# A change to a kernel

A Trainium2 kernel in raw Bass. Each change is traced through the code before it is run; then its result is given, and at the end why.

## The inputs

From the reference program:

~~~python
kernel_name = 'mk_hybrid_d4_jaxref_r8_c849c6'
~~~

The reference program's inputs, by name, type and shape:

~~~text
L0_attn_a_x: float32 [2, 1024, 128]
L0_attn_a_Wq: float32 [128, 128]
L0_attn_a_bq: float32 [128]
L0_attn_a_Wk: float32 [128, 128]
L0_attn_a_bk: float32 [128]
L0_attn_a_Wv: float32 [128, 128]
L0_attn_a_bv: float32 [128]
L0_attn_a_Wo: float32 [128, 128]
L0_attn_a_bo: float32 [128]
L0_attn_b_Wq: float32 [128, 128]
L0_attn_b_Wk: float32 [128, 32]
L0_attn_b_Wv: float32 [128, 32]
L0_attn_b_Wo: float32 [128, 128]
L0_ffn_w1: float32 [128, 512]
L0_ffn_b1: float32 [512]
L0_ffn_w2: float32 [512, 128]
L0_ffn_b2: float32 [128]
L1_attn_a_ln1_w: float32 [128]
L1_attn_a_ln1_b: float32 [128]
L1_attn_a_conv_w: float32 [128, 1, 4]
L1_attn_a_conv_b: float32 [128]
L1_attn_a_qk_w: float32 [128, 128]
L1_attn_a_v_w: float32 [128, 128]
L1_attn_a_g_w: float32 [128, 128]
L1_attn_a_g_b: float32 [128]
L1_attn_a_o_w: float32 [128, 128]
L1_attn_a_onorm_w: float32 [128]
L1_attn_a_onorm_b: float32 [128]
L1_attn_a_gamma_attn: float32 [16, 1, 1]
L1_attn_a_ln2_w: float32 [128]
L1_attn_a_ln2_b: float32 [128]
L1_attn_a_gate_w: float32 [512, 128]
L1_attn_a_up_w: float32 [512, 128]
L1_attn_a_down_w: float32 [128, 512]
L1_attn_a_gamma1: float32 [128]
L1_attn_a_gamma2: float32 [128]
L1_attn_b_Wq: float32 [128, 128]
L1_attn_b_bq: float32 [128]
L1_attn_b_Wk: float32 [128, 128]
L1_attn_b_bk: float32 [128]
L1_attn_b_Wv: float32 [128, 128]
L1_attn_b_bv: float32 [128]
L1_attn_b_Wo: float32 [128, 128]
L1_attn_b_bo: float32 [128]
L1_ffn_wqkv: float32 [2, 128, 1536]
L1_ffn_q_scale: float32 [2, 64]
L1_ffn_k_scale: float32 [2, 64]
L1_ffn_wo: float32 [2, 512, 128]
L1_ffn_ln_g: float32 [2, 128]
L1_ffn_ln_b: float32 [2, 128]
L1_ffn_w1: float32 [2, 128, 682]
L1_ffn_b1: float32 [2, 682]
L1_ffn_w2: float32 [2, 341, 128]
L1_ffn_b2: float32 [2, 128]
L2_attn_a_Wq: float32 [128, 128]
L2_attn_a_bq: float32 [128]
L2_attn_a_Wk: float32 [128, 128]
L2_attn_a_bk: float32 [128]
L2_attn_a_Wv: float32 [128, 128]
L2_attn_a_bv: float32 [128]
L2_attn_a_Wo: float32 [128, 128]
L2_attn_a_bo: float32 [128]
L2_attn_b_ln_g: float32 [128]
L2_attn_b_ln_b: float32 [128]
L2_attn_b_sq_w: float32 [128, 128]
L2_attn_b_sq_b: float32 [128]
L2_attn_b_srw_w: float32 [128, 128]
L2_attn_b_srw_b: float32 [128]
L2_attn_b_res_scale: float32 [1]
L2_attn_b_in_proj_w: float32 [128, 512]
L2_attn_b_conv_w: float32 [256, 4]
L2_attn_b_conv_b: float32 [256]
L2_attn_b_x_proj_w: float32 [256, 40]
L2_attn_b_dt_w: float32 [8, 256]
L2_attn_b_dt_b: float32 [256]
L2_attn_b_A_log: float32 [256, 16]
L2_attn_b_D: float32 [256]
L2_attn_b_out_proj_w: float32 [256, 128]
L2_ffn_W_fc: float32 [512, 128]
L2_ffn_ln_w: float32 [512]
L2_ffn_ln_b: float32 [512]
L2_ffn_W_proj: float32 [128, 512]
L3_attn_a_Wq: float32 [8, 128, 128]
L3_attn_a_bq: float32 [8, 128]
L3_attn_a_Wk: float32 [8, 128, 128]
L3_attn_a_bk: float32 [8, 128]
L3_attn_a_Wv: float32 [8, 128, 128]
L3_attn_a_bv: float32 [8, 128]
L3_attn_a_Wo: float32 [8, 128, 128]
L3_attn_a_bo: float32 [8, 128]
L3_attn_a_g1: float32 [8, 128]
L3_attn_a_be1: float32 [8, 128]
L3_attn_a_g2: float32 [8, 128]
L3_attn_a_be2: float32 [8, 128]
L3_attn_a_W1: float32 [8, 128, 512]
L3_attn_a_c1: float32 [8, 512]
L3_attn_a_W2: float32 [8, 512, 128]
L3_attn_a_c2: float32 [8, 128]
L3_attn_a_gf: float32 [128]
L3_attn_a_bef: float32 [128]
L3_attn_b_theta_log: float32 [64]
L3_attn_b_nu_log: float32 [64]
L3_attn_b_gamma_log: float32 [64]
L3_attn_b_B_re: float32 [64, 128]
L3_attn_b_B_im: float32 [64, 128]
L3_attn_b_C_re: float32 [128, 64]
L3_attn_b_C_im: float32 [128, 64]
L3_attn_b_D: float32 [128]
L3_ffn_ln1_scale: float32 [128]
L3_ffn_ln1_shift: float32 [128]
L3_ffn_wq: float32 [128, 128]
L3_ffn_wk: float32 [128, 128]
L3_ffn_wv: float32 [128, 128]
L3_ffn_wo: float32 [128, 128]
L3_ffn_bo: float32 [128]
L3_ffn_ln2_scale: float32 [128]
L3_ffn_ln2_shift: float32 [128]
L3_ffn_gate_w: float32 [128, 8]
L3_ffn_w1: float32 [8, 128, 256]
L3_ffn_w2: float32 [8, 128, 256]
L3_ffn_w3: float32 [8, 256, 128]
~~~

## The kernel

This version passes the check below. Parts that the changes do not touch are left out, as marked.

~~~python
import numpy as np
import concourse.bass as bass
from concourse import mybir
from contextlib import ExitStack
F32 = mybir.dt.float32
BF16 = mybir.dt.bfloat16
I32 = mybir.dt.int32
ACT = mybir.ActivationFunctionType
ALU = mybir.AluOpType
AX = mybir.AxisListType
PLAN = ["L0a", "L0f", "L0b", "L0f", "L1a", "L1f0", "L1f1", "L1b", "L1f0", "L1f1", "L2a", "L2f", "L2m", "L2f",
        "L3a0", "L3a1", "L3a2", "L3a3", "L3a4", "L3a5", "L3a6", "L3a7", "L3f", "L3l", "L3f"]
# ... lines 13 to 59 left out
def xpos_tables():
    half = np.arange(0, 64, 2, dtype=np.float32)
# ... lines 62 to 66 left out
    scale = base[None, :] ** power[:, None]
# ... lines 68 to 89 left out
def layout(sec, i):
# ... lines 91 to 114 left out
    if sec in ("L1f0", "L1f1"):
# ... lines 116 to 124 left out
        def b1():
# ... lines 126 to 197 left out
    def up(self, key=None, by=1):
        self.line = self.flags.line_of(self.name)
        self.line[1] += by
        self.at[key] = self.newest()
        return (self.line[0], by)
    def also(self, key):
        self.at[key] = self.newest()
    def on(self, key):
        return (None, 0) if COUNTING[0] else self.at[key]
    def newest(self):
        return (self.line[0], self.line[1])
# ... lines 209 to 233 left out
    def wait_ge(self, sem, value):
        if self.seen.get(id(sem), 0) < value:
            self.seen[id(sem)] = value
            self.e.wait_ge(sem, value)
# ... lines 238 to 244 left out
def attention_order(causal):
# ... lines 246 to 267 left out
    def maxima(until, now):
        nonlocal issued, n
        while n < len(pairs) and issued + wide(pairs[n]) / 2 <= until:
            k, i, rr, k0 = pairs[n]
# ... lines 272 to 280 left out
    rest = [x[0] for x in waiting]
# ... lines 282 to 305 left out
def program(nc, plan, wall, half, pad, xin, out):
    where, _ = places(plan)
    ctx = ExitStack()
    with ctx:
# ... lines 310 to 315 left out
        AR = sb("AR", 12 * 2048 + 1024)
        H16 = ctx.enter_context(nc.sbuf_tensor("H16", [128, 1320], BF16))
        TP = sb("TP", 8 * 512)
# ... lines 319 to 323 left out
        PS = ctx.enter_context(nc.psum_tensor("PS", [128, 4096], F32))
        F = Flags(nc, ctx)
# ... lines 326 to 329 left out
        free = {}
        order = {causal: attention_order(causal) for causal in (False, True)}
        units_of = {causal: attention_units(causal) for causal in (False, True)}
        def bank(k, n=512):
            return PS[:, 512 * k:512 * k + n]
        def slot(k, n=512):
            return TP[:, 512 * k:512 * k + n]
        def big(k, n=1):
            return AR[:, 2048 * k:2048 * (k + n)]
# ... lines 339 to 343 left out
        cs = lambda c: slice(512 * c, 512 * c + 512)
        ts_ = lambda t: slice(128 * t, 128 * t + 128)
# ... lines 346 to 354 left out
        def mm(e, o, *pairs):
            for n, (l, r) in enumerate(pairs):
                t = e.matmul(o, l, r, start=(n == 0), stop=(n == len(pairs) - 1))
            return t
        def stt(e, o, a, s, b, f1, f2):
            return e.scalar_tensor_tensor(out=o, in0=a, scalar=s, in1=b, op0=f1, op1=f2)
        def copy(e, o, i):
            return e.activation(o, i, ACT.Copy, scale=1.0)
# ... lines 363 to 426 left out
        ALL = range(4)
# ... lines 428 to 446 left out
        def stacked(e, w, v, f, n=16):
            split = thirds(f, n)
            rest = f[:, 352:352 + 4 * n].rearrange("p (i n) -> p i n", i=4)
# ... lines 450 to 743 left out
        def split_dve(e, w, k, n, parts, c, f, bias):
            rest = slot(5 + n % 3)
# ... lines 746 to 773 left out
        def attention_pe(e, w, s, V, vhead, causal, wo, added):
            units = units_of[causal]
            for kind, n, *args in order[causal]:
                if kind == "max":
                    k, i, rr, k0 = args
# ... lines 779 to 898 left out
        def attention_dve(e, w, s, causal, add):
            for kind, n, *args in order[causal]:
                if kind == "max":
                    k, i, rr, k0 = args
# ... lines 903 to 1074 left out
        def glu_pe(e, w, k, n, ready, gate, up, down, m_all, banks, added):
            at, h = glu_places(m_all, banks)
            for c in range(5):
# ... lines 1078 to 1088 left out
                if c >= 1:
# ... lines 1090 to 1092 left out
                    mm(e, bank(b), *[(down[:, ts_(m)], slot(h[c - 1, m])) for m in range(m_all)]).then_inc(*F.glu_down.up((k, c - 1)))
                    free[b] = added(c - 1)
                yield
        def glu_act(e, w, k, f, bias, m_all, banks):
            at, h = glu_places(m_all, banks)
            for c in ALL:
                for m in range(m_all):
# ... lines 1100 to 1103 left out
                    if bias is None:
                        e.activation(slot(h[c, m]), bank(at["gate", c, m]), f).then_inc(*F.glu_bent.up((k, c, m)))
                    else:
                        e.activation(slot(h[c, m]), bank(at["gate", c, m]), f, bias=bias[:, m:m + 1]).then_inc(*F.glu_bent.up((k, c, m)))
                yield
        def glu_dve(e, w, k, bias, m_all, banks, add):
            at, h = glu_places(m_all, banks)
            for c in range(5):
                if c < 4:
                    for m in range(m_all):
# ... lines 1114 to 1118 left out
                        else:
                            stt(e, hh, p, bias[:, m:m + 1], hh, ALU.add, ALU.mult).then_inc(*F.glu_h.up((k, c, m)))
# ... lines 1121 to 1124 left out
        def l1a_pe(e, w, s, W):
# ... lines 1126 to 1147 left out
            for c in ALL:
                w.wait_ge(*F.conv_parts.on((s, c)))
                w.wait_ge(*free[c])
                turned(e, bank(c), slot(4 + c)).then_inc(*F.conv_turned.up((s, c)))
            for c in ALL:
                w.wait_ge(*F.conv_rows.on((s, c)))
                mm(e, bank(c), (H["EXP8"], turned_rows(slot(4 + c)))).then_inc(*F.conv_wide.up((s, c)))
# ... lines 1155 to 1163 left out
        def l1a_act(e, w, s, W):
            n, xc, v, g, h = big(0), big(3), big(6), big(7), big(11)
            drain(ln_act(e, w, (s, 1), h, ALL, LA, LB, W("ln1_w"), W("ln1_b")))
            for c in (1, 3):
                w.wait_ge(*F.ln_out.on(((s, 1), c)))
                copy(e, HP[:, c // 2, 515:1027], h[:, cs(c)]).then_inc(*F.conv_in_act.up((s, c)))
            w.wait_ge(*F.conv_zero.on(s))
            for c in ALL:
                w.wait_ge(*F.conv_qk.on((s, c)))
                e.activation(slot(c), bank(c), ACT.Square).then_inc(*F.conv_k_squared.up((s, c)))
                copy(e, KPAD[:, c // 2, 1 + 512 * (c % 2):513 + 512 * (c % 2)], bank(c)).then_inc(*F.conv_k.up((s, c)))
            for c in ALL:
                w.wait_ge(*F.conv_g.on((s, c)))
                e.activation(g[:, cs(c)], bank(4 + c), ACT.Sigmoid, bias=W("g_b")).then_inc(*F.conv_gate.up((s, c)))
            w.wait_ge(*F.conv_norm_max.on((s, 3)))
            rsqrt_act(e, w, s, SM[:, 0:256], slot(0, 256))
            for c in ALL:
                w.wait_ge(*F.conv_v.on((s, c)))
                copy(e, v[:, cs(c)], bank(4 + c)).then_inc(*F.conv_v_copied.up((s, c)))
            for c in ALL:
                w.wait_ge(*F.conv_turned.on((s, c)))
                copy(e, turned_rows(slot(4 + c)), bank(c)[0:48, :]).then_inc(*F.conv_rows.up((s, c)))
            for c in ALL:
                w.wait_ge(*F.conv_o.on((s, c)))
                copy(e, xc[:, cs(c)], bank(4 + c)).then_inc(*F.conv_o_copied.up((s, c)))
            drain(ln_act(e, w, (s, 2), h, ALL, LA, LB, W("onorm_w"), W("onorm_b")))
            drain(ln_act(e, w, (s, 3), n, ALL, LA, LB, W("ln2_w"), W("ln2_b")))
            drain(glu_act(e, w, s, ACT.Silu, None, 4, LATE))
        def l1a_dve(e, w, s, W):
# ... lines 1193 to 1206 left out
            for b in range(2):
# ... lines 1208 to 1210 left out
                e.tensor_scalar(o, HP[:, b, 3:1027], W("cw")[:, 3:4], W("conv_b"), ALU.mult, ALU.add).then_inc(*F.dve_step.up())
# ... lines 1212 to 1220 left out
            for c in ALL:
                stacked(e, w, SM[:, 64 * c:64 * c + 64], slot(4 + c)).then_inc(*F.conv_parts.up((s, c)))
# ... lines 1223 to 1227 left out
            for b in range(2):
                t_ = slice(1024 * b, 1024 * b + 1024)
                if b == 0:
                    w.wait_ge(*F.conv_gate.on((s, 1)))
                    w.wait_ge(*F.conv_v_copied.on((s, 1)))
                    e.tensor_tensor(s1[:, t_], v[:, t_], g[:, t_], ALU.mult).then_inc(*F.dve_step.up())
                    w.wait_ge(*F.dve_step.newest())
                    e.tensor_tensor(s1[:, t_], s1[:, t_], dec, ALU.mult).then_inc(*F.conv_decayed.up((s, 0)))
                w.wait_ge(*F.conv_decayed1.on(s) if b else F.conv_decayed.on((s, 0)))
                w.wait_ge(*F.conv_k_unit.on((s, 2 * b + 1)))
                e.tensor_tensor(v[:, t_], KPAD[:, b, 0:1024], W("rot"), ALU.add).then_inc(*F.dve_step.up())
                w.wait_ge(*F.dve_step.newest())
                e.tensor_tensor(s1[:, t_], s1[:, t_], v[:, t_], ALU.mult).then_inc(*F.dve_step.up())
                w.wait_ge(*F.dve_step.newest())
                e.tensor_tensor_scan(v[:, t_], C("ONE")[:, 0:1].to_broadcast([128, 1024]), s1[:, t_], 0.0, ALU.mult, ALU.add).then_inc(*F.dve_step.up())
                w.wait_ge(*F.dve_step.newest())
                w.wait_ge(*F.conv_rdecay.on(s))
                e.tensor_tensor(v[:, t_], v[:, t_], rdec, ALU.mult).then_inc(*F.dve_step.up())
                w.wait_ge(*F.dve_step.newest())
                e.tensor_tensor(v[:, t_], v[:, t_], KPAD[:, b, 1:1025], ALU.mult).then_inc(*F.conv_mixed.up((s, b)))
            drain(ln_dve(e, w, (s, 2), ALL, LA))
            for c in ALL:
                w.wait_ge(*F.ln_out.on(((s, 2), c)))
                stt(e, x1[:, cs(c)], h[:, cs(c)], W("gamma1"), n[:, cs(c)], ALU.mult, ALU.add).then_inc(*F.conv_x1.up((s, c)))
            drain(ln_dve(e, w, (s, 3), ALL, LA))
            def add(e, w, c, p):
                stt(e, x1[:, cs(c)], p, W("gamma2"), x1[:, cs(c)], ALU.mult, ALU.add).then_inc(*F.conv_x2.up((s, c)))
# ... lines 1255 to 1285 left out
        PROJ = [("q", "sq", "sqs", "tqc", "tqs", QH), ("k", "sk", "sks", "tkc", "tks", KH)]
        ITEMS = [(r, z) for z in (1, 0) for r in range(4)]
# ... lines 1288 to 1329 left out
        def shift_act(e, w, k, src, ready, c):
            w.wait_ge(*ready)
            copy(e, big(1)[0:64, cs(c)], src[0:64, cs(c)]).then_inc(*F.half_copied.up(k))
# ... lines 1333 to 1344 left out
        def l1f_pe(e, w, s, W0):
# ... lines 1346 to 1407 left out
            def scores(u, g):
                c, r, i = unit(u)
                z, sv, top, P = c % 2, score_at(u), c % 2 == 0 and i == 0, slice(64 * g, 64 * g + 64)
# ... lines 1411 to 1417 left out
            def values(u, part):
                c, r, i = unit(u)
                tb, tile = PTR[u % 3], 4 * (c % 2) + i
                for g in range(2):
                    d, o = slice(128 * r + 64 * g, 128 * r + 64 * g + 64), bank(3)[64 * g:64 * g + 64, ts_(i)]
# ... lines 1423 to 1474 left out
        def l1f_act(e, w, s, W0):
# ... lines 1476 to 1479 left out
            for u in SLOTS:
# ... lines 1481 to 1483 left out
                if 0 <= u < UNITS:
# ... lines 1485 to 1490 left out
                    for z in range(2):
                        t = e.activation(pw[:, z, :], sv[:, z, :], ACT.Exp, bias=nm[:, 2 + z:3 + z], scale=rq[:, z:z + 1], accum_out=nm[:, 4 + z:5 + z])
                    t.then_inc(*F.win_exp.up((s, u)))
                if 0 <= u - 4 < UNITS and u % 4 == 3:
# ... lines 1495 to 1498 left out
                    copy(e, OB[:, r, :], bank(3)).then_inc(*F.win_o.up((s, g, r)))
                for x in first + second:
                    name, g, j = x
                    if name == "a":
# ... lines 1503 to 1507 left out
                        copy(e, RAW[j % 2], bank(at[x])).then_inc(*F.head_raw.up((s, g, j)))
                        e.activation(slot(j % 4), bank(at[x]), ACT.Square).then_inc(*F.head_squared.up((s, g, j)))
                    if name == "v":
# ... lines 1511 to 1513 left out
                        copy(e, VH[:, 4 * (g % 2) + j, :], bank(at[x])).then_inc(*F.head_v_copied.up((s, g, j)))
                    if name == "turn":
                        w.wait_ge(*F.head_turned.on((s, g)))
                        copy(e, turned_rows(PARTS[g % 2], 8), bank(at[x])[0:24, :]).then_inc(*F.head_rows.up((s, g)))
                    if name == "back":
                        drain(norm[g])
                    if name == "gate":
# ... lines 1521 to 1523 left out
                        e.activation(GH[j], bank(at[x]), ACT.Gelu, bias=W(g)("b1")[:, 3 + j:4 + j]).then_inc(*F.geglu_bent.up((s, g, j)))
# ... lines 1525 to 1529 left out
        def l1f_dve(e, w, s, W0):
# ... lines 1531 to 1535 left out
            def gated(items):
                for name, g, j in items:
                    if name == "up":
                        w.wait_ge(*F.geglu_up.on((s, g, j)))
                        w.wait_ge(*F.geglu_bent.on((s, g, j)))
                        stt(e, GH[j], bank(at[name, g, j]), W(g)("b1")[:, j:j + 1], GH[j], ALU.add, ALU.mult).then_inc(*F.geglu_h.up((s, g, j)))
            for u in SLOTS:
# ... lines 1543 to 1557 left out
                for item in first + second:
                    name, g, j = item
                    c = g % 4
                    if name == "a":
                        r, z = ITEMS[j]
                        _, scale, _, table, _, dst = PROJ[z]
                        w.wait_ge(*F.head_squared.on((s, g, j)))
                        stt(e, dst[:, r, g % 2, :], bank(at[item]), W(g)(scale), W(g)(table)[:, cs(g % 2)], ALU.mult, ALU.mult).then_inc(*F.head_cos.up((s, g, j)))
# ... lines 1566 to 1584 left out
                    if name == "down":
                        done = F.geglu_x
                        w.wait_ge(*F.geglu_down.on((s, g)))
                        stt(e, x[:, cs(c)], bank(at[item]), W(g)("b2"), x1[:, cs(c)], ALU.add, ALU.add).then_inc(*done.up((s + g // 4, c)))
                        if g < 4:
                            shift_dve(e, w, (s, 0, g + 4), x, done.on((s, g)), c)
                for name, g, j in l1f_dense(u - 2)[0] if u > -15 else []:
                    if name == "a":
                        _, _, scale, _, table, _ = PROJ[ITEMS[j][1]]
                        w.wait_ge(*swap_in[j % 4].on((s, g, j)))
                        stt(e, slot(4 + j % 4), slot(4 + j % 4), W(g)(scale), W(g)(table)[:, cs(g % 2)], ALU.mult, ALU.mult).then_inc(*F.head_sin.up((s, g, j)))
# ... lines 1596 to 1614 left out
        def l1f_pool(e, w, s, W0):
            for u in SLOTS:
# ... lines 1617 to 1621 left out
                for name, g, j in l1f_dense(u - 2)[0] if u > -15 else []:
                    if name == "a":
# ... lines 1624 to 1626 left out
                        e.tensor_tensor(d, d, slot(4 + j % 4), ALU.add).then_inc(*F.head_sum.up((s, g, j)))
# ... lines 1628 to 1643 left out
        def l1f_sp(e, w, s):
            for g in range(8):
# ... lines 1646 to 1649 left out
                for j in range(8):
                    done, into = swap_in[j % 4], slot(4 + j % 4)
# ... lines 1652 to 1656 left out
        PROB = [AR[:, 4 * 2048 + 1024 * i:4 * 2048 + 1024 * i + 1024] for i in range(3)]
        PROBT = [AR[:, 6 * 2048 + 1024 * i:6 * 2048 + 1024 * i + 1024] for i in range(2)]
        VL = big(3).rearrange("p (t n) -> p t n", n=128)
        ROWS = [(b, i) for b in range(2) for i in range(8)]
        def l2a_pe(e, w, s, W):
            n, q, kk = big(0), big(1), big(2)
            for side, wn in enumerate(("wq", "wk")):
# ... lines 1664 to 1705 left out
        def l2a_act(e, w, s, W):
            n, q, kk = big(0), big(1), big(2)
            for side, (bn, dst) in enumerate((("bq", q), ("bk", kk))):
                for c in ALL:
                    w.wait_ge(*F.one_qk.on((s, side, c)))
                    e.activation(dst[:, cs(c)], bank(4 * (1 - side) + c), ACT.Identity, bias=W(bn)).then_inc(*F.one_qk_copied.up((s, side, c)))
            for i in range(16):
                w.wait_ge(*F.one_v.on((s, i)))
                copy(e, VL[:, i, :], bank(LATE[i % 8], 128)).then_inc(*F.one_v_copied.up((s, i)))
            sc = float(np.float32(128.0) ** np.float32(-0.5))
            for u in range(len(ROWS) + 2):
                if u < len(ROWS):
# ... lines 1718 to 1722 left out
                    e.activation(PROB[u % 3][:, 0:wide], PS[:, 512 * ks:512 * ks + wide], ACT.Exp, bias=SM[:, 60 + u:61 + u], scale=sc,
                                 accum_out=SM[:, 80 + u:81 + u]).then_inc(*F.one_exp.up((s, u)))
                if 1 <= u <= len(ROWS):
# ... lines 1726 to 1729 left out
                    copy(e, PROBT[(u - 1) % 2][:, 0:wide], PS[:, 2048:2048 + wide]).then_inc(*F.one_pt.up((s, u - 1)))
                if u >= 2:
                    b, i = ROWS[u - 2]
                    w.wait_ge(*F.one_pv.on((s, u - 2)))
                    copy(e, n[:, ts_(8 * b + i)], bank(6 + u % 2, 128)).then_inc(*F.one_out.up((s, u - 2)))
        def l2a_dve(e, w, s, W):
            sc = float(np.float32(128.0) ** np.float32(-0.5))
            for u, (b, i) in enumerate(ROWS):
# ... lines 1738 to 1764 left out
        def l2f_pe(e, w, s, W):
# ... lines 1766 to 1772 left out
            for c, step in l2f_skew():
# ... lines 1774 to 1788 left out
                if step == 2:
                    w.wait_ge(*F.wide_squared.on((s, c, 3)))
                    w.wait_ge(*free[k])
                    for i in range(4):
                        t = mm(e, bank(k)[:, i:i + 1], *[(slot(4 * (c % 2) + m)[:, ts_(i)], C("AVG")[:, 0:1]) for m in range(4)])
# ... lines 1794 to 1810 left out
        def l2f_act(e, w, s, W):
            at = l2f_banks()
            for c, step in l2f_skew():
                if step == 0:
                    for m in range(4):
                        w.wait_ge(*F.wide_up.on((s, c, m)))
                        e.activation(HM[:, m, cs(c)], bank(at["up", c, m]), ACT.Gelu, bias=0.0).then_inc(*F.wide_gelu.up((s, c, m)))
                if step == 1:
                    w.wait_ge(*F.wide_mean.on((s, c)))
                    e.activation(mean_slot(c), bank(at[1, c]), ACT.Copy, scale=0.25).then_inc(*F.wide_mean_copied.up((s, c)))
                    for m in range(4):
# ... lines 1822 to 1824 left out
                        e.activation(slot(4 * (c % 2) + m), HM[:, m, cs(c)], ACT.Square).then_inc(*F.wide_squared.up((s, c, m)))
                if step == 3:
                    for m in range(4):
                        w.wait_ge(*F.wide_scaled.on((s, c, m)))
                        e.activation(HM[:, m, cs(c)], HM[:, m, cs(c)], ACT.Identity, bias=W("b")[:, m:m + 1]).then_inc(*F.wide_shifted.up((s, c, m)))
        def l2f_dve(e, w, s, W):
            at = l2f_banks()
            for z, name in enumerate(("wf", "wp")):
# ... lines 1833 to 1840 left out
                e.tensor_scalar(slot(4 + z), W(name), gm, None, ALU.is_gt)
                w.wait_ge(*F.dve_step.newest())
                e.tensor_scalar(slot(6 + z), W(name), ng, None, ALU.is_lt).then_inc(*F.dve_step.up())
                w.wait_ge(*F.dve_step.newest())
                e.tensor_tensor(WQ[name], slot(4 + z), slot(6 + z), ALU.subtract).then_inc(*F.ternary.up((s, z)))
            for c, step in l2f_skew():
                if step == 1:
                    w.wait_ge(*F.wide_mean_copied.on((s, c)))
                    for m in (0, 2):
                        e.tensor_tensor(HM[:, m, cs(c)], HM[:, m, cs(c)], mean_slot(c), ALU.subtract).then_inc(*F.wide_centred.up((s, c, m)))
# ... lines 1851 to 1853 left out
                if step == 3:
                    w.wait_ge(*F.wide_spread.on((s, c)))
                    for m in range(4):
# ... lines 1857 to 1859 left out
                        stt(e, hm, hm, W("w")[:, m:m + 1], bank(at[3, c]), ALU.mult, ALU.mult).then_inc(*F.wide_scaled.up((s, c, m)))
# ... lines 1861 to 1863 left out
        def l2f_pool(e, w, s, W):
            for c, step in l2f_skew():
                if step == 1:
                    w.wait_ge(*F.wide_mean_copied.on((s, c)))
                    for m in (1, 3):
                        e.tensor_tensor(HM[:, m, cs(c)], HM[:, m, cs(c)], mean_slot(c), ALU.subtract).then_inc(*F.wide_centred_pool.up((s, c, m)))
                if step == 2:
                    w.wait_ge(*F.wide_eps.on((s, c)))
                    v = SV[:, 16 + 4 * c:20 + 4 * c]
                    e.tensor_tensor(v, v, C("MHALF")[:, 0:4], ALU.pow).then_inc(*F.wide_rstd.up((s, c)))
        UP = AR[:, 2 * 2048:2 * 2048 + 4 * 1027].rearrange("p (d b t) -> p d b t", d=2, b=2)
        MZ = AR[:, 5 * 2048:7 * 2048].rearrange("p (d t) -> p d t", d=2)
        MU = AR[:, 7 * 2048:9 * 2048].rearrange("p (d t) -> p d t", d=2)
        MD = AR[:, 9 * 2048:11 * 2048].rearrange("p (d t) -> p d t", d=2)
        DU = AR[:, 2 * 2048:4 * 2048].rearrange("p (d t) -> p d t", d=2)
# ... lines 1879 to 1885 stand in the diff
        BS = [big(1)[:, 0:1024], big(1)[:, 1024:2048]]
        PB_, PC_ = PS[:, 0:1024], PS[:, 1024:2048]
        MY = PS[:, 3072:4096]
        STEPS = [(b, d, j) for b in range(2) for d in range(2) for j in range(16)]
        def l2m_pe(e, w, s, W):
            n, h, y = big(0), big(1), big(1)
            drain(ln_pe(e, w, (s, 1), n, lambda c: [F.ln_out.on((s, c))], ALL, LA, LB))
            for c in ALL:
                w.wait_ge(*F.ln_out.on(((s, 1), c)))
# ... lines 1895 to 1922 stand in the diff
                if 0 <= k < len(STEPS):
                    b, d, j = STEPS[k]
                    w.wait_ge(*free[2])
                    w.wait_ge(*free[3])
                    for o in range(2):
                        t = mm(e, PC_[:, cs(o)], (H["J32"][:, 16 + j:17 + j].to_broadcast([96, 128]), BC[0:96, 1024 * b + 512 * o:1024 * b + 512 * o + 512]))
                    t.then_inc(*F.ssm_c.up((s, k)))
                    free[2] = free[3] = F.ssm_hc.on((s, k))
                if k + 2 < len(STEPS):
# ... lines 1932 to 1934 left out
                    for o in range(2):
                        t = mm(e, PB_[:, cs(o)], (H["J32"][:, j:j + 1].to_broadcast([96, 128]), BC[0:96, 1024 * b + 512 * o:1024 * b + 512 * o + 512]))
                    t.then_inc(*F.ssm_b.up((s, k + 2)))
                    free[0] = free[1] = F.ssm_b_copied.on((s, k + 2))
                if k >= 1:
# ... lines 1940 to 1944 left out
                    for o in range(2):
                        t = e.matmul(MY[:, cs(o)], C("I"), DB[(k - 1) % 4][:, cs(o)], start=(j == 0), stop=(j == 15))
                    t.then_inc(*F.ssm_y.up((s, k - 1)))
                    if j == 15:
                        free[6] = free[7] = F.ssm_y_added.on((s, b, d))
            free[4] = free[5] = F.ssm_scan.on((s, len(STEPS) - 1))
            for c in ALL:
# ... lines 1952 to 1954 left out
                mm(e, bank(c), *[(W("out")[:, ts_(d)], MZ[:, d, cs(c)]) for d in range(2)]).then_inc(*F.ssm_out.up((s, c)))
                free[c] = F.ssm_out_copied.on((s, c))
            for c in ALL:
                w.wait_ge(*F.ssm_out_copied.on((s, c)))
                w.wait_ge(*free[4 + c])
                mm(e, bank(4 + c), (W("srw_w"), y[:, cs(c)])).then_inc(*F.ssm_srw.up((s, c)))
                free[4 + c] = F.ssm_squared.on((s, c))
        def l2m_act(e, w, s, W):
# ... lines 1963 to 2008 stand in the diff
                                 scale=MA[:, 16 * d + j:16 * d + j + 1]).then_inc(*F.ssm_da.up((s, k)))
                if k + 2 < len(STEPS):
                    if k >= 0:
                        w.wait_ge(*F.ssm_bu.on((s, k)))
                    w.wait_ge(*F.ssm_b.on((s, k + 2)))
                    copy(e, BS[k % 2], PB_).then_inc(*F.ssm_b_copied.up((s, k + 2)))
            for c in ALL:
                w.wait_ge(*F.ssm_out.on((s, c)))
                copy(e, y[:, cs(c)], bank(c)).then_inc(*F.ssm_out_copied.up((s, c)))
        def l2m_dve(e, w, s, W):
            n, h, y = big(0), big(1), big(1)
            w.wait_ge(*F.ssm_a.on(s))
            e.tensor_scalar(MA, MA, -1.0, None, ALU.mult).then_inc(*F.ssm_a_negated.up(s))
            drain(ln_dve(e, w, (s, 1), ALL, LA))
            for c in ALL:
                w.wait_ge(*F.ssm_sq.on((s, c)))
                stt(e, h[:, cs(c)], bank(4 + c), W("sq_b"), h[:, cs(c)], ALU.add, ALU.add).then_inc(*F.ssm_h.up((s, c)))
            w.wait_ge(*F.ssm_zero.on(s))
            for b in range(2):
# ... lines 2028 to 2053 stand in the diff
                w.wait_ge(*F.ssm_bu.on((s, k)))
                e.tensor_tensor_scan(hs, DA, db, 0.0, ALU.mult, ALU.add).then_inc(*F.ssm_scan.up((s, k)))
                w.wait_ge(*F.ssm_scan.on((s, k)))
                w.wait_ge(*F.ssm_c.on((s, k)))
# ... lines 2058 to 2065 stand in the diff
            for c in ALL:
                w.wait_ge(*F.ssm_srw.on((s, c)))
                w.wait_ge(*F.ssm_out_copied.on((s, c)))
                stt(e, y[:, cs(c)], bank(4 + c), W("srw_b"), y[:, cs(c)], ALU.add, ALU.mult).then_inc(*F.ssm_squared.up((s, c)))
                w.wait_ge(*F.ssm_squared.on((s, c)))
                stt(e, y[:, cs(c)], y[:, cs(c)], W("rs"), n[:, cs(c)], ALU.mult, ALU.add).then_inc(*F.ssm_end.up((s, c)))
        def l2m_pool(e, w, s, W):
            w.wait_ge(*x_ready(s - 1, 3))
# ... lines 2074 to 2088 stand in the diff
            for c in ALL:
                w.wait_ge(*F.ssm_end.on((s, c)))
                e.tensor_tensor(X[:, cs(c)], X[:, cs(c)], big(1)[:, cs(c)], ALU.add).then_inc(*x_done[c].up(s))
        def stream(z):
            chunks = range(2 * z, 2 * z + 2)
            banks = list(range(4 * z, 4 * z + 4))
            own = list(range(8 * z, 8 * z + 8))
            return chunks, banks, own, dict(zip(chunks, banks[0:2])), dict(zip(chunks, banks[2:4])), dict(zip(chunks, own[0:2]))
        def interleave(runs):
# ... lines 2098 to 2105 left out
        def layers_pe(e, w, s0, z):
            chunks, banks, own, A, B, sq = stream(z)
            h, r1, h1, r2 = big(0), big(6), big(7), big(8)
            yield from ln_pe(e, w, (s0, "in"), X, lambda c: [x_ready(s0 - 1, c)], chunks, A, B, sq)
            for l in range(8):
# ... lines 2111 to 2113 left out
                yield from ln_pe(e, w, (k, "a"), r1, lambda c: [F.la_sum.on((k, c))], chunks, A, B, sq)
                yield from mlp_pe(e, w, k, h1, normal((k, "a")), W("w1"), W("w2"), chunks, banks, own, lambda c: F.mlp_sum.on((k, c)))
                yield from ln_pe(e, w, (k, "b"), r2, lambda c: [F.mlp_sum.on((k, c))], chunks, A, B, sq)
            yield from ln_pe(e, w, (s0, "out"), h, lambda c: [F.ln_out.on(((s0 + 7, "b"), c))], chunks, A, B, sq)
        def layers_act(e, w, s0, z):
            chunks, banks, own, A, B, sq = stream(z)
            h, r1, h1, r2 = big(0), big(6), big(7), big(8)
# ... lines 2121 to 2128 left out
            yield from ln_act(e, w, (s0, "out"), r1, chunks, A, B, W("gf"), W("bef"), sq)
        def layers_dve(e, w, s0, z):
            chunks, banks, own, A, B, sq = stream(z)
            h, r1, h1, r2 = big(0), big(6), big(7), big(8)
            yield from ln_dve(e, w, (s0, "in"), chunks, A, sq)
            for l in range(8):
                k, W = s0 + l, weights(s0 + l)
                w.wait_ge(*w_in[k % 2].on(k))
                def mid(e, w, c, p):
                    stt(e, r1[:, cs(c)], p, W("bo"), h[:, cs(c)], ALU.add, ALU.add).then_inc(*F.la_sum.up((k, c)))
                def end(e, w, c, p):
                    stt(e, r2[:, cs(c)], p, W("c2"), h1[:, cs(c)], ALU.add, ALU.add).then_inc(*F.mlp_sum.up((k, c)))
# ... lines 2141 to 2169 left out
        HB = [AR[:, 6 * 2048 + 512 * i:6 * 2048 + 512 * i + 512] for i in range(8)]
        WB = [AR[:, 8 * 2048 + 512 * i:8 * 2048 + 512 * i + 512] for i in range(4)]
# ... lines 2172 to 2177 left out
        def l3f_pe(e, w, s, W):
# ... lines 2179 to 2197 left out
            for u in range(len(MOE) + 1):
                if u < len(MOE):
# ... lines 2200 to 2204 left out
                    for m in range(2):
                        o = slice(256 * x + 128 * m, 256 * x + 128 * m + 128)
# ... lines 2207 to 2224 left out
        def l3f_act(e, w, s, W):
# ... lines 2226 to 2230 left out
            copy(e, SC, bank(4, 128).rearrange("p (t e) -> p t e", e=8)).then_inc(*F.moe_gate_copied.up(s))
            w.wait_ge(*F.moe_gate_low.on(s))
            e.activation(SC, SC, ACT.Exp, bias=0.0, scale=1.0).then_inc(*F.moe_gate_exp.up(s))
            for c in ALL:
                w.wait_ge(*F.moe_weight_turned.on((s, c)))
                copy(e, WT[0:24, cs(c)], bank(c)[0:24, :]).then_inc(*F.moe_weight_rows.up((s, c)))
            g = 0
            for u in range(len(MOE)):
# ... lines 2239 to 2242 left out
                copy(e, WB[u % 4], bank(k)).then_inc(*F.moe_weight_copied.up((s, u)))
                for m in range(2):
# ... lines 2245 to 2248 left out
                    e.activation(HB[(2 * u + m) % 8], bank(k), ACT.Silu).then_inc(*F.moe_silu.up((s, u, m)))
        def l3f_dve(e, w, s, W):
            n, h, hm, x1 = big(0), big(10), big(3), big(0)
            drain(ln_dve(e, w, (s, 1), ALL, LA))
            def mid(e, w, c, p):
                stt(e, x1[:, cs(c)], p, W("bo"), n[:, cs(c)], ALU.add, ALU.add).then_inc(*F.moe_x1.up((s, c)))
# ... lines 2255 to 2274 left out
            e.tensor_tensor(SC, SC, wide, ALU.subtract).then_inc(*F.moe_gate_low.up(s))
# ... lines 2276 to 2299 left out
        def l3f_pool(e, w, s, W):
# ... lines 2301 to 2303 left out
            for u, (c, x) in enumerate(MOE):
# ... lines 2305 to 2337 left out
        def l3l_dve(e, w, s, W):
# ... lines 2339 to 2345 left out
            for o, off in ((5, 0.0), (6, 0.25)):
# ... lines 2347 to 2350 left out
                e.tensor_scalar(lru(7), lru(7), MAGIC, None, ALU.subtract).then_inc(*F.dve_step.up())
                w.wait_ge(*F.dve_step.newest())
                stt(e, lru(o), lru(7), -HI, lru(0), ALU.mult, ALU.add).then_inc(*F.dve_step.up())
                w.wait_ge(*F.dve_step.newest())
                stt(e, lru(o), lru(7), -LO, lru(o), ALU.mult, ALU.add).then_inc(*F.dve_step.up())
# ... lines 2356 to 2362 left out
            while wide < 1024:
# ... lines 2364 to 2366 left out
                stt(e, TC[:, wide:2 * wide], TC[:, 0:wide], cn, z[:, 0:wide], ALU.mult, ALU.subtract)
                e.tensor_scalar(z[:, 1024:1024 + wide], TS_[:, 0:wide], cn, None, ALU.mult).then_inc(*F.dve_step.up())
                w.wait_ge(*F.dve_step.newest())
                stt(e, TS_[:, wide:2 * wide], TC[:, 0:wide], sn, z[:, 1024:1024 + wide], ALU.mult, ALU.add).then_inc(*F.dve_step.up())
# ... lines 2371 to 2373 left out
            for c in ALL:
                pos, k = cs(c % 2), (2 * c + 4) % 8
                w.wait_ge(*F.lru_b.on((s, c)))
                stt(e, v[:, cs(c)], bank(k), lru(3), TC[:, pos], ALU.mult, ALU.mult).then_inc(*F.lru_cos.up((s, c)))
                w.wait_ge(*F.lru_bs.on((s, c)))
                stt(e, z[:, cs(c)], bank(k + 1), lru(4), TS_[:, pos], ALU.mult, ALU.mult).then_inc(*F.lru_sin.up((s, c)))
            w.wait_ge(*F.lru_lambda.on(s))
            for b in range(2):
                t_ = slice(1024 * b, 1024 * b + 1024)
                w.wait_ge(*F.lru_in.on((s, 2 * b + 1)))
                e.tensor_tensor_scan(g[:, t_], lru(2).to_broadcast([128, 1024]), v[:, t_], 0.0, ALU.mult, ALU.add).then_inc(*F.dve_step.up())
                w.wait_ge(*F.dve_step.newest())
                stt(e, v[:, t_], g[:, t_], C("SGN"), TC, ALU.mult, ALU.mult)
                stt(e, g[:, t_], g[:, t_], -1.0, TS_, ALU.mult, ALU.mult).then_inc(*F.lru_back.up((s, b)))
                for c in (2 * b, 2 * b + 1):
                    w.wait_ge(*F.lru_out.on((s, c)))
                    stt(e, n[:, cs(c)], n[:, cs(c)], W("D"), bank(4 + c), ALU.mult, ALU.add).then_inc(*F.lru_y.up((s, c)))
# ... lines 2391 to 2412 left out
        def preamble(w):
            w.wait_ge(*F.consts_in.on("half"))
            w.wait_ge(*F.x_in.on("x"))
        def sp_main(e):
# ... lines 2417 to 2419 left out
            e.dma_start(H16[:, :], half[:, :]).then_inc(*F.consts_in.up("half", 16))
            e.dma_start(X[:, :], xin[:, :]).then_inc(*F.x_in.up("x", 16))
            load(e, 0)
            for s, sec in enumerate(plan):
# ... lines 2424 to 2442 left out
        def pe_main(e):
# ... lines 2444 to 2449 left out
            for s, sec in enumerate(plan):
# ... lines 2451 to 2456 left out
        def act_main(e):
# ... lines 2458 to 2461 left out
            for s, sec in enumerate(plan):
# ... lines 2463 to 2468 left out
        def dve_main(e):
# ... lines 2470 to 2473 left out
            for s, sec in enumerate(plan):
# ... lines 2475 to 2480 left out
        def pool_main(e):
# ... lines 2482 to 2486 left out
            for s, sec in enumerate(plan):
# ... lines 2488 to 2514 left out
def kernel(**inputs):
# ... lines 2516 to 2526 left out
    half = np.concatenate([a for _, a in consts], 1).astype(ml_dtypes.bfloat16)
# ... lines 2528 to 2531 left out
    ah = nc.dram_tensor("half", half.shape, BF16, kind="ExternalInput").ap()
# ... lines 2533 to 2536 left out
    r = _run(nc, [{"wall": wall, "half": half, "pad": pad, "x_in": x}], core_ids=[0])
    return r.results[0]["x_out"].reshape(128, 2, 1024).transpose(1, 2, 0)
~~~

## The check

Each version is built for the chip and then run in the instruction-level simulator with its race detector on. The run must end, and the outputs must be finite and agree with the reference within bounds. A version can fail by a data race, a semaphore race, a deadlock, NaN or inf, wrong values, a read of memory that it has not written, or a refusal by the build. The simulator fills memory that was never written with NaN and refuses most reads of bytes that still belong to an earlier tile. The race detector takes semaphore waits and drains, with what follows from them, as order. Queue order serves between TensorE's matmuls and transposes, except in the row-tile case below; on another engine it does not order a compute instruction's write after an earlier compute instruction's read, whatever the distance. It also counts as data races, when nothing orders them, two engines on one PSUM bank and 32-partition quadrant, reads included; two matmuls from different row tiles of one tiling mode into one bank and quadrant; and two Pool instructions in which different Q7 cores both read or both write the same 16 partitions, the cores being counted from each operand's start partition. A wait on an engine's compute instruction covers its earlier compute instructions. Most reads of SBUF or PSUM bytes last written under another tensor's name are refused, padding included.

## Change 1, to the kernel above

~~~diff
--- before.py
+++ after.py
@@ -1879,7 +1879,13 @@
         BC = big(11).bitcast(BF16)
         MA = SM[:, 128:160]
         DTB = big(1)[0:8, :]
-        SOFT = [(slot(3), slot(4), slot(5)), (slot(6), slot(7), AR[:, 24576:25088])]
+        SOFT = [big(4), TP[:, 0:2048]]
+        LOW = [(slot(4 + c % 2)[0:32, :], slot(6)[0:32, 256 * (c % 2):256 * (c % 2) + 256].bitcast(BF16)) for c in range(4)]
+        IN = [(c, d) for c in range(4) for d in range(2)] + [(c, d) for c in range(4) for d in range(2, 4)]
+        def soft(c, d):
+            return SOFT[c // 2][:, 1024 * d + 512 * (c % 2):1024 * d + 512 * (c % 2) + 512]
+        def soft_half(b, d):
+            return SOFT[b][:, 1024 * d:1024 * d + 1024]
         DA = PS[:, 2048:3072]
         DB = [TP[:, 2048:3072], TP[:, 3072:4096], AR[:, 23552:24576], AR[:, 24576:25600]]
         HS = [big(4)[:, 0:1024], big(4)[:, 1024:2048]]
@@ -1895,28 +1901,32 @@
                 w.wait_ge(*free[4 + c])
                 mm(e, bank(4 + c), (W("sq_w"), h[:, cs(c)])).then_inc(*F.ssm_sq.up((s, c)))
                 free[4 + c] = F.ssm_h.on((s, c))
-            for c in ALL:
+            for n_, (c, d) in enumerate(IN):
+                k = n_ % 8
                 w.wait_ge(*F.ssm_h.on((s, c)))
-                for d in range(4):
-                    k = (4 * c + d) % 8
-                    w.wait_ge(*free[k])
-                    mm(e, bank(k), (W("in")[:, ts_(d)], h[:, cs(c)])).then_inc(*F.ssm_in.up((s, c, d)))
-                    free[k] = F.ssm_in_copied.on((s, c, d))
-            for c in ALL:
-                k0, k1 = 4 * (c % 2), 4 * (c % 2) + 1
-                w.wait_ge(*F.ssm_silu.on((s, 1, c // 2)))
-                w.wait_ge(*free[k0])
-                mm(e, bank(k0)[0:8, :], *[(W("xp")[:, 40 * d:40 * d + 8], MU[:, d, cs(c)]) for d in range(2)]).then_inc(*F.ssm_dt.up((s, c)))
-                free[k0] = F.ssm_dt_copied.on((s, c))
-                w.wait_ge(*free[k1])
-                mm(e, bank(k1)[0:32, :], *[(W("xp")[:, 40 * d + 8:40 * d + 40], MU[:, d, cs(c)]) for d in range(2)]).then_inc(*F.ssm_bc.up((s, c)))
-                free[k1] = F.ssm_bc_rest.on((s, c))
-                w.wait_ge(*F.ssm_dt_copied.on((s, c)))
-                for d in range(2):
-                    k = 4 * (c % 2) + 2 + d
-                    w.wait_ge(*free[k])
-                    mm(e, bank(k), (W("dtw")[0:8, ts_(d)], DTB[:, cs(c)])).then_inc(*F.ssm_delta.up((s, c, d)))
-                    free[k] = F.ssm_relu.on((s, c, d))
+                w.wait_ge(*free[k])
+                mm(e, bank(k), (W("in")[:, ts_(d)], h[:, cs(c)])).then_inc(*F.ssm_in.up((s, c, d)))
+                free[k] = (F.ssm_tap if d < 2 else F.ssm_z).on((s, c, d))
+            for b in range(2):
+                w.wait_ge(*F.ssm_silu.on((s, 1, b)))
+                for c in (2 * b, 2 * b + 1):
+                    k0, k1 = 4 * (c % 2), 4 * (c % 2) + 1
+                    w.wait_ge(*free[k0])
+                    mm(e, bank(k0)[0:8, :], *[(W("xp")[:, 40 * d:40 * d + 8], MU[:, d, cs(c)]) for d in range(2)]).then_inc(*F.ssm_dt.up((s, c)))
+                    free[k0] = F.ssm_dt_copied.on((s, c))
+                    w.wait_ge(*free[k1])
+                    mm(e, bank(k1)[0:32, :], *[(W("xp")[:, 40 * d + 8:40 * d + 40], MU[:, d, cs(c)]) for d in range(2)]).then_inc(*F.ssm_bc.up((s, c)))
+                    free[k1] = F.ssm_bc_rest.on((s, c))
+                for c in (2 * b, 2 * b + 1):
+                    w.wait_ge(*F.ssm_dt_copied.on((s, c)))
+                    for d in range(2):
+                        k = 4 * (c % 2) + 2 + d
+                        w.wait_ge(*free[k])
+                        if b:
+                            w.wait_ge(*F.ssm_abs.on((s, c - 2, d)))
+                        mm(e, bank(k), (W("dtw")[0:8, ts_(d)], DTB[:, cs(c)])).then_inc(*F.ssm_delta.up((s, c, d)))
+                        free[k] = F.ssm_relu.on((s, c, d))
+            w.wait_ge(*F.ssm_abs.on((s, 3, 1)))
             w.wait_ge(*F.ssm_bc_low.on((s, 3)))
             w.wait_ge(*F.ssm_bc_mid.on((s, 3)))
             for k in range(-2, len(STEPS) + 1):
@@ -1963,46 +1973,52 @@
             h, y = big(1), big(1)
             e.activation(MA, W("al"), ACT.Exp, bias=0.0, scale=1.0).then_inc(*F.ssm_a.up(s))
             drain(ln_act(e, w, (s, 1), h, ALL, LA, LB, W("ln_g"), W("ln_b")))
-            for c in ALL:
-                for d in range(4):
-                    p = bank((4 * c + d) % 8)
-                    w.wait_ge(*F.ssm_in.on((s, c, d)))
-                    if d < 2:
-                        copy(e, UP[:, d, c // 2, 3 + 512 * (c % 2):515 + 512 * (c % 2)], p).then_inc(*F.ssm_in_copied.up((s, c, d)))
-                    else:
-                        e.activation(MZ[:, d - 2, cs(c)], p, ACT.Silu).then_inc(*F.ssm_in_copied.up((s, c, d)))
+            for n_, (c, d) in enumerate(IN):
+                p = bank(n_ % 8)
+                w.wait_ge(*F.ssm_in.on((s, c, d)))
+                if d < 2:
+                    copy(e, UP[:, d, c // 2, 3 + 512 * (c % 2):515 + 512 * (c % 2)], p)
+                    e.activation(MU[:, d, cs(c)], p, ACT.Identity, bias=W("conv_b")[:, d:d + 1], scale=W("cw")[:, 4 * d + 3:4 * d + 4]).then_inc(*F.ssm_tap.up((s, c, d)))
+                else:
+                    e.activation(MZ[:, d - 2, cs(c)], p, ACT.Silu).then_inc(*F.ssm_z.up((s, c, d)))
+            def middle(c):
+                rest, q1 = LOW[c]
+                w.wait_ge(*F.ssm_bc_rest.on((s, c)))
+                copy(e, q1, rest).then_inc(*F.ssm_q1.up((s, c)))
+                w.wait_ge(*F.ssm_q1.on((s, c)))
+                copy(e, BC[32:64, cs(c)], q1).then_inc(*F.ssm_bc_mid.up((s, c)))
             for b in range(2):
+                both = (2 * b, 2 * b + 1)
                 for d in range(2):
                     o = MU[:, d, 1024 * b:1024 * b + 1024]
                     w.wait_ge(*F.ssm_conv.on((s, d, b)))
                     e.activation(o, o, ACT.Silu).then_inc(*F.ssm_silu.up((s, d, b)))
-            for c in ALL:
-                q1 = slot(2)[0:32, 256 * (c % 2):256 * (c % 2) + 256].bitcast(BF16)
-                w.wait_ge(*F.ssm_dt.on((s, c)))
-                copy(e, DTB[:, cs(c)], bank(4 * (c % 2))[0:8, :]).then_inc(*F.ssm_dt_copied.up((s, c)))
-                w.wait_ge(*F.ssm_bc.on((s, c)))
-                copy(e, BC[0:32, cs(c)], bank(4 * (c % 2) + 1)[0:32, :]).then_inc(*F.ssm_bc_high.up((s, c)))
-                w.wait_ge(*F.ssm_bc_rest.on((s, c)))
-                copy(e, q1, slot(c % 2)[0:32, :]).then_inc(*F.ssm_q1.up((s, c)))
-                w.wait_ge(*F.ssm_q1.on((s, c)))
-                copy(e, BC[32:64, cs(c)], q1).then_inc(*F.ssm_bc_mid.up((s, c)))
+                for c in both:
+                    w.wait_ge(*F.ssm_dt.on((s, c)))
+                    copy(e, DTB[:, cs(c)], bank(4 * (c % 2))[0:8, :]).then_inc(*F.ssm_dt_copied.up((s, c)))
+                for c in both:
+                    w.wait_ge(*F.ssm_bc.on((s, c)))
+                    copy(e, BC[0:32, cs(c)], bank(4 * (c % 2) + 1)[0:32, :]).then_inc(*F.ssm_bc_high.up((s, c)))
+                for c in both:
+                    for d in range(2):
+                        w.wait_ge(*F.ssm_delta.on((s, c, d)))
+                        e.activation(soft(c, d), bank(4 * (c % 2) + 2 + d), ACT.Abs, bias=W("dt_b")[:, d:d + 1]).then_inc(*F.ssm_abs.up((s, c, d)))
+                for c in both:
+                    middle(c)
+            for b in range(2):
                 for d in range(2):
-                    r1, r2, r3 = SOFT[d]
-                    b1, p = W("dt_b")[:, d:d + 1], bank(4 * (c % 2) + 2 + d)
-                    if c:
-                        w.wait_ge(*F.ssm_softplus.on((s, c - 1, d)))
-                    w.wait_ge(*F.ssm_delta.on((s, c, d)))
-                    e.activation(r1, p, ACT.Abs, bias=b1).then_inc(*F.act_step.up())
-                    e.activation(r3, p, ACT.Relu, bias=b1).then_inc(*F.ssm_relu.up((s, c, d)))
-                    w.wait_ge(*F.act_step.newest())
-                    e.activation(r2, r1, ACT.Exp, scale=-1.0).then_inc(*F.act_step.up())
-                    w.wait_ge(*F.act_step.newest())
-                    e.activation(r1, r2, ACT.Ln, bias=1.0).then_inc(*F.ssm_log.up((s, c, d)))
+                    w.wait_ge(*F.ssm_abs.on((s, 2 * b + 1, d)))
+                    e.activation(soft_half(b, d), soft_half(b, d), ACT.Exp, scale=-1.0).then_inc(*F.ssm_small.up((s, b, d)))
+            for b in range(2):
+                for d in range(2):
+                    w.wait_ge(*F.ssm_small.on((s, b, d)))
+                    e.activation(soft_half(b, d), soft_half(b, d), ACT.Ln, bias=1.0).then_inc(*F.ssm_log.up((s, b, d)))
             w.wait_ge(*F.ssm_a_negated.on(s))
-            w.wait_ge(*F.ssm_softplus.on((s, 3, 1)))
             for k in range(-2, len(STEPS)):
                 if k >= 0:
                     b, d, j = STEPS[k]
+                    if j == 0:
+                        w.wait_ge(*F.ssm_softplus.on((s, b, d)))
                     if k >= 1:
                         w.wait_ge(*F.ssm_scan.on((s, k - 1)))
                     e.activation(DA, MD[:, d, 1024 * b:1024 * b + 1024], ACT.Exp,
@@ -2028,26 +2044,31 @@
                 for d in range(2):
                     o = MU[:, d, 1024 * b:1024 * b + 1024]
                     cw = W("cw")[:, 4 * d:4 * d + 4]
-                    w.wait_ge(*F.ssm_in_copied.on((s, 2 * b + 1, d)))
-                    e.tensor_scalar(o, UP[:, d, b, 3:1027], cw[:, 3:4], W("conv_b")[:, d:d + 1], ALU.mult, ALU.add).then_inc(*F.dve_step.up())
+                    w.wait_ge(*F.ssm_tap.on((s, 2 * b + 1, d)))
                     for j in range(3):
-                        w.wait_ge(*F.dve_step.newest())
+                        if j:
+                            w.wait_ge(*F.dve_step.newest())
                         t = stt(e, o, UP[:, d, b, j:j + 1024], cw[:, j:j + 1], o, ALU.mult, ALU.add)
                         t.then_inc(*(F.dve_step.up() if j < 2 else F.ssm_conv.up((s, d, b))))
-            for c in ALL:
-                rest = slot(c % 2)[0:32, :]
-                q1 = slot(2)[0:32, 256 * (c % 2):256 * (c % 2) + 256].bitcast(BF16)
-                w.wait_ge(*F.ssm_bc_high.on((s, c)))
-                e.tensor_tensor(rest, bank(4 * (c % 2) + 1)[0:32, :], BC[0:32, cs(c)], ALU.subtract).then_inc(*F.ssm_bc_rest.up((s, c)))
-                w.wait_ge(*F.ssm_q1.on((s, c)))
-                w.wait_ge(*F.ssm_bc_rest.on((s, c)))
-                e.tensor_tensor(BC[64:96, cs(c)], rest, q1, ALU.subtract).then_inc(*F.ssm_bc_low.up((s, c)))
+            for b in range(2):
+                both = (2 * b, 2 * b + 1)
+                for c in both:
+                    w.wait_ge(*F.ssm_bc_high.on((s, c)))
+                    e.tensor_tensor(LOW[c][0], bank(4 * (c % 2) + 1)[0:32, :], BC[0:32, cs(c)], ALU.subtract).then_inc(*F.ssm_bc_rest.up((s, c)))
+                for c in both:
+                    for d in range(2):
+                        w.wait_ge(*F.ssm_abs.on((s, c, d)))
+                        e.tensor_scalar(MD[:, d, cs(c)], bank(4 * (c % 2) + 2 + d), W("dt_b")[:, d:d + 1], 0.0, ALU.add, ALU.max).then_inc(*F.ssm_relu.up((s, c, d)))
+                for c in both:
+                    w.wait_ge(*F.ssm_q1.on((s, c)))
+                    w.wait_ge(*F.ssm_bc_rest.on((s, c)))
+                    e.tensor_tensor(BC[64:96, cs(c)], LOW[c][0], LOW[c][1], ALU.subtract).then_inc(*F.ssm_bc_low.up((s, c)))
+            for b in range(2):
                 for d in range(2):
-                    w.wait_ge(*F.ssm_log.on((s, c, d)))
-                    e.tensor_tensor(MD[:, d, cs(c)], SOFT[d][0], SOFT[d][2], ALU.add).then_inc(*F.ssm_softplus.up((s, c, d)))
-            for d in range(2):
-                w.wait_ge(*F.ssm_du.on((s, d)))
-                e.tensor_scalar(MU[:, d, :], MU[:, d, :], W("D")[:, d:d + 1], None, ALU.mult).then_inc(*F.ssm_ud.up((s, d)))
+                    m = MD[:, d, 1024 * b:1024 * b + 1024]
+                    w.wait_ge(*F.ssm_log.on((s, b, d)))
+                    w.wait_ge(*F.ssm_relu.on((s, 2 * b + 1, d)))
+                    e.tensor_tensor(m, m, soft_half(b, d), ALU.add).then_inc(*F.ssm_softplus.up((s, b, d)))
             for k, (b, d, j) in enumerate(STEPS):
                 t_, db, hs = slice(1024 * b, 1024 * b + 1024), DB[k % 4], HS[k % 2]
                 w.wait_ge(*F.ssm_da.on((s, k)))
@@ -2058,8 +2079,8 @@
                 e.tensor_tensor(db, hs, PC_, ALU.mult).then_inc(*F.ssm_hc.up((s, k)))
                 if j == 15:
                     w.wait_ge(*F.ssm_y.on((s, k)))
-                    w.wait_ge(*F.ssm_ud.on((s, d)))
-                    e.tensor_tensor(MU[:, d, t_], MY, MU[:, d, t_], ALU.add).then_inc(*F.ssm_y_added.up((s, b, d)))
+                    w.wait_ge(*F.ssm_du.on((s, b, d)))
+                    stt(e, MU[:, d, t_], MU[:, d, t_], W("D")[:, d:d + 1], MY, ALU.mult, ALU.add).then_inc(*F.ssm_y_added.up((s, b, d)))
             for c in ALL:
                 w.wait_ge(*F.ssm_y_added.on((s, c // 2, 0)))
                 e.tensor_tensor(MZ[:, 0, cs(c)], MZ[:, 0, cs(c)], MU[:, 0, cs(c)], ALU.mult).then_inc(*F.ssm_gated.up((s, c)))
@@ -2074,15 +2095,19 @@
             e.memset(UP[:, :, :, 0:3], 0.0).then_inc(*F.ssm_zero.up(s))
             drain(ln_pool(e, w, (s, 1), ALL))
             w.wait_ge(*F.ssm_silu.on((s, 1, 1)))
-            for d in range(2):
-                w.wait_ge(*F.ssm_softplus.on((s, 3, 1)))
-                e.tensor_tensor(DU[:, d, :], MD[:, d, :], MU[:, d, :], ALU.mult).then_inc(*F.ssm_du.up((s, d)))
+            def du(b, d):
+                half = slice(1024 * b, 1024 * b + 1024)
+                w.wait_ge(*F.ssm_softplus.on((s, b, d)))
+                e.tensor_tensor(DU[:, d, half], MD[:, d, half], MU[:, d, half], ALU.mult).then_inc(*F.ssm_du.up((s, b, d)))
+            du(0, 0)
             for k, (b, d, j) in enumerate(STEPS):
-                w.wait_ge(*F.ssm_du.on((s, d)))
+                w.wait_ge(*F.ssm_du.on((s, b, d)))
                 w.wait_ge(*F.ssm_b_copied.on((s, k)))
                 if k >= 4:
                     w.wait_ge(*F.ssm_y.on((s, k - 4)))
                 e.tensor_tensor(DB[k % 4], DU[:, d, 1024 * b:1024 * b + 1024], BS[k % 2], ALU.mult).then_inc(*F.ssm_bu.up((s, k)))
+                if j == 7 and (b, d) != (1, 1):
+                    du(*((b, 1) if d == 0 else (1, 0)))
             for c in ALL:
                 w.wait_ge(*F.ssm_y_added.on((s, c // 2, 1)))
                 e.tensor_tensor(MZ[:, 1, cs(c)], MZ[:, 1, cs(c)], MU[:, 1, cs(c)], ALU.mult).then_inc(*F.ssm_gated_pool.up((s, c)))
~~~

### Trace

1. The diff, hunk by hunk.
- Hunk 1: SOFT becomes two 2048-column areas, `big(4)` and `TP[:, 0:2048]`. LOW sits in slots 4, 5 and 6. IN reorders the input projections, and `soft` and `soft_half` are new.
- Hunk 2 (PE): it follows IN, frees banks by `ssm_tap` or `ssm_z`, splits dt/bc/delta by batch b, and adds `ssm_abs` waits.
- Hunk 3 (ACT): it copies into UP and writes a first tap into MU. Per b it then does Silu, dt and bc copies, Abs into `soft`, and `middle`. Exp and Ln on halves follow.
- Hunk 4 (ACT steps): the softplus wait is at j == 0.
- Hunk 5 (DVE): three conv taps onto MU, bc_rest, relu into MD, bc_low, the softplus add; the D multiply is gone.
- Hunk 6 (DVE): D is folded into an stt with MY.
- Hunk 7 (Pool): `du(b, d)` runs in halves, three of them inside the step loop.

2. Addresses in AR, fp32 columns, 25600 in all.
- `big(4)` = 8192..10239, so `soft(0,0)` = 8192..8703, `soft(1,0)` = 8704..9215, `soft(0,1)` = 9216..9727.
- UP is `AR[:, 2 * 2048:2 * 2048 + 4 * 1027]` = 4096..8203. The (d, b) block starts at 4096 + 1027(2d + b), so UP[1,1] spans 7177..8203.
- MZ = 10240..14335, MU = 14336..18431, MD = 18432..22527, and BC's used part = 22528..23551.
- UP therefore runs 12 columns into `big(4)`. UP[:, 1, 1, 1015:1027] is AR 8192..8203, inside `soft(0,0)`.

3. Who touches 8192..8203 before the new Abs? ACT writes it with the copy for c = 3, d = 1, to UP columns 515..1026. DVE reads it in the conv for b = 1, d = 1: `stt(e, o, UP[:, d, b, j:j + 1024], cw[:, j:j + 1], o, ALU.mult, ALU.add)`. For j = 0 the last column is 7177 + 1023 = 8200, for j = 1 it is 8201, and for j = 2 it is 8202. All three taps read into the overlap.

4. Is the Abs into `soft(0,0)` held until conv(1,1) has read? ACT by hand in trip b = 0:
- It waits `ssm_conv (s,0,0)` and `(s,1,0)` for Silu. Both are batch 0.
- It waits `ssm_dt` and `ssm_bc` for c = 0 and 1.
- It waits `ssm_delta (s,0,0)` and issues Abs into 8192..8703.
The `ssm_conv (s,1,1)` wait belongs to trip b = 1, after this Abs. DVE issues the convs in order (b,d) = (0,0), (0,1), (1,0), (1,1), so a wait on batch 0's convs covers nothing of batch 1.

5. Could the order arrive through PE? Before delta(0,0), PE has waited `ssm_silu (s,1,0)`, which ACT raises after conv(d=1, b=0). It has also waited `ssm_dt_copied (s,0)` and `(s,1)`, and free[0], [1], [4], [5] and [2]. The second half of IN left those at `ssm_z` values: bank 2 is n_ = 10, that is (1,2). All of these are ACT increments. `free[k1] = F.ssm_bc_rest.on((s, c))` is a DVE increment that does follow the conv, but PE first waits on it when bank 1 or 5 is reused in b = 1. The extra `ssm_abs` wait is also `if b`.

6. Does anything in ACT wait on a later DVE instruction first? `middle(c)` waits `ssm_bc_rest`, which DVE issues after all four convs, but `middle` comes after the four Abs of b = 0. `ssm_relu` is waited by PE for b = 1 only. No path runs from conv(1,1)'s reads to Abs(0,0)'s write. The earlier SOFT used slots and `AR[:, 24576:25088]`, clear of UP. The overlap is thus an unordered read and write across ACT and DVE. Time favours the bad order too: after conv(d=1, b=0) DVE still has six 1024-column passes, against one Silu, small matmuls and copies.

7. Would values suffer as well? If Abs lands first, the taps take |delta + bias| for the last columns of batch 1, wrong in MU near t = 1012..1023. That is a consequence of the same race.

8. HS over `big(4)`. Scan k = 0 writes 8192..9215, and DVE read that in softplus(0,0). `ssm_da (s,0)` follows ACT's softplus(0,0) wait, so that WAR is ordered. HS[1] = 9216..10239 was read by softplus(0,1). DVE's own wait on `ssm_scan (s,0)` precedes scan 1 and covers earlier DVE instructions. Closed.

9. LOW and DB. DB[0] covers slots 4 and 5, DB[1] slots 6 and 7. Pool's first write waits `ssm_b_copied (s,0)`, behind PE's `ssm_bc_low (s,3)` and `ssm_bc_mid (s,3)` waits. For b = 1, bc_rest(2) rewrites slot 4 after bc_low(0)'s read. Its gate is `ssm_bc_high (s,2)`, whose PE matmul `ssm_bc (s,2)` waits free[1] = bc_rest(0) only, yet ACT's high copy stands after Silu(b = 1). Neither covers DVE's bc_low(0). ACT has meanwhile read slot 4 in `middle(0)`, ahead of high(2) on ACT. For the DVE read, bank 0 of dt(2) waits an ACT value. Delta(2) waits relu(0), itself before bc_low(0), but it stands on PE after the `ssm_bc (s,2)` matmul. Hence bc_rest(2) after bc_low(0)'s read looks to rest on DVE queue order, with bc_high(2) possible earlier: a second race candidate under the stated rule for a write after an earlier read.

10. PSUM banks. Abs (ACT) precedes relu (DVE) through `ssm_abs`, and delta(2) waits relu(0) and abs(0). Rest follows high. MY's banks 6 and 7 wait free = relu(3, d), and DA's banks 4 and 5 come after the softplus waits. No clash found.

11. Deadlock. ACT trip 0 needs DVE's bc_rest, which needs high(0), issued earlier on ACT. DVE's bc_low(0) needs q1(0), which needs only bc_rest(0). Pool's du(0,1) at j = 7 needs softplus(0,1), issued before the DVE steps. No cycle. The final stt reads MY as its only PSUM tensor input, which is legal, and waits `ssm_du (s,b,d)` before overwriting MU.

12. Forecast. Met first should be a data race between ACT's Abs into `soft(0,0)` and DVE's conv(b = 1, d = 1) reads of UP, over AR columns 8192..8202. It holds on every schedule, as no wait orders the pair. The LOW reuse of step 9 ranks behind it, and wrong values would only follow from the race.

Verdict before the run: it fails with a data race (chance of passing: 4 in 100).

### Result

The version failed with a data race.

~~~text
RaceCondition: Single-core race (core 0)
WRITE(AR) without proper synchronization with prior op READ(AR) which is DVE instruction #4084, but this WRITE is only synchronized with DVE instructions through #4080.
Prior Instruction I-39776 : DVE TensorScalarPtr wait:S[ssm_act]>=9 out=[dt.float32@AR_set+17408:[[25600, 128], [1, 1024]]] in=[dt.float32@AR_set+7177:[[25600, 128], [1, 1024]], dt.float32@WS0_set+1364:[[7309, 128], [1, 1]], dt.float32@AR_set+17408:[[25600, 128], [1, 1024]]] op0=AluOpType.mult reverse0=False op1=AluOpType.add reverse1=False apply_transpose=False is_tensor_scalar_addr=False is_scalar_tensor_tensor=True is_tensor_tensor_scan=False negate_second_output=False  update:S[dve_dve]++1
Current Instruction I-28828 : ACT Activation wait:S[ssm_pe]>=25 out=[dt.float32@AR_set+8192:[[25600, 128], [1, 512]]] in=[dt.float32@PS_set+1024:[[4096, 128], [1, 512]], dt.float32@WS0_set+1407:[[7309, 128], [1, 1]], 1, 0] func=ActivationFunctionType.Abs  update:S[ssm_act]++1
~~~

## Trying a fix

Steps 2 to 6 found this: DVE #4084 reads `UP[1,1]` from column 7177 through 8200, while ACT's `Abs` for `soft(0, 0)` writes from 8192, synchronised only through DVE #4080. ACT must wait for `ssm_conv (s, 1, 1)`. Step 9's slot reuse is mended too, with `ssm_bc_low (s, c - 2)`.

~~~diff
--- before.py
+++ after.py
@@ -2002,4 +2002,5 @@
                 for c in both:
                     for d in range(2):
+                        w.wait_ge(*F.ssm_conv.on((s, 1, 1)))
                         w.wait_ge(*F.ssm_delta.on((s, c, d)))
                         e.activation(soft(c, d), bank(4 * (c % 2) + 2 + d), ACT.Abs, bias=W("dt_b")[:, d:d + 1]).then_inc(*F.ssm_abs.up((s, c, d)))
@@ -2054,4 +2055,6 @@
                 both = (2 * b, 2 * b + 1)
                 for c in both:
+                    if b:
+                        w.wait_ge(*F.ssm_bc_low.on((s, c - 2)))
                     w.wait_ge(*F.ssm_bc_high.on((s, c)))
                     e.tensor_tensor(LOW[c][0], bank(4 * (c % 2) + 1)[0:32, :], BC[0:32, cs(c)], ALU.subtract).then_inc(*F.ssm_bc_rest.up((s, c)))
~~~

The last tap of conv(1,1) now precedes every Abs, so all three overlapping reads are covered. Those convs need only taps that ACT issued earlier, so no cycle arises. The second wait orders the bc_low reads of slots 4 and 5 before their rewrite; the reuse of slot 6 is ordered by ACT's wait on bc_rest already. No space or increment count changes. The remaining risk is a hidden fault, such as how left-out code assigns `ssm_relu`, now raised by DVE, to a semaphore. Chance of passing: 82 in 100.

The patched version passed the check.

The run confirms that the patched version ends cleanly. It tests the two hunks together, so the `ssm_bc_low` wait is not proven alone, and nothing was run on a chip. The patch cures the fault by ordering the reads before the write. It gives up the overlap of batch 0's Abs with batch 1's convs. Exchanging the two areas of `SOFT` could keep that, with a DVE wait on `ssm_softplus` before the first scan. The forecast's "need only taps that ACT issued earlier" is false: DVE also waits for Pool's `ssm_zero`.

## Why change 1 failed

The rule, from the check's statement, is that only waits, drains and what follows from them order two engines. Before the change the softplus scratch lay clear of UP, so Abs needed no order against the convs' reads.

A chip would be exposed too: the Trainium skill's architecture page calls unsynced concurrent access to the same memory a real hazard. The damage itself is not run.

The trace in hindsight. The forecast was right. Steps 2 to 6 decided it.
Step 1 numbers seven hunks; the diff has six, and its "Hunk 4" is the end of the third.
Step 5, PE has waited "`ssm_dt_copied (s,0)` and `(s,1)`" before delta(0,0): only `(s,0)`; the wait for `(s,1)` stands after both deltas of c = 0. Both are ACT increments, so no chain is gained or lost.
Step 6, "`ssm_relu` is waited by PE for b = 1 only": the step loop's waits on `free[2]` and `free[3]` are for it as well. The waits for banks 6 and 7 there are in left-out lines.
Step 7, "t = 1012..1023": UP column 1015 minus j = 2 gives 1013..1023.
Step 9, "waits free[1] = bc_rest(0) only": the `ssm_silu` wait and `free[0]` stand before it; neither covers bc_low(0).
Step 11, "needs only bc_rest(0)": q1(0) also queues behind four Abs that wait `ssm_delta`; no cycle follows.
The result settles the Abs race. Step 9's second race was not reported; the patched version closes it with the added `ssm_bc_low` wait.

To carry over. When scratch moves into a region next to another view such as UP, compute both end columns. Where they overlap, check that the new writer is ordered, by a wait, a drain or what follows from them, after every earlier access of those columns. Here that includes the last batch's reads, though the writer belongs to batch 0.
